# A change to a kernel

A Trainium2 kernel in raw Bass. Each change is traced through the code before it is run; then its result is given, and at the end why.

## The inputs

From the reference program:

~~~python
kernel_name = 'mk_gnn_resnorm_d1_gnn_r8_827ac8'
_drawn_inputs = setup_inputs
def setup_inputs(seed: int=0):
    np.random.seed(seed)
    _w = jnp.asarray
    def _rec_inputs():
        import jax
        import jax.numpy as jnp
        _gk = jax.random.key(seed)
        x = -0.000202 + 1 * jax.random.normal(jax.random.fold_in(_gk, 1), (12500, 64), jnp.float32)
        src = jax.random.randint(jax.random.fold_in(_gk, 2), (200000,), 0, 12500, jnp.int32)
        dst = jnp.minimum((12500 * jax.random.uniform(jax.random.fold_in(_gk, 3), (200000,)) ** 2.0).astype(jnp.int32), 99999)
        _o = jnp.argsort(dst, stable=True)
        src = src[_o]
        dst = dst[_o]
        edge_attr_41 = -0.000138925 + 0.999911 * jax.random.normal(jax.random.fold_in(_gk, 12), (200000, 41), jnp.float32)
        return (x, src, dst, edge_attr_41)
    x, src, dst, edge_attr_41 = _rec_inputs()
    def _L0_gnn_setup():
        import jax, jax.numpy as jnp
        import numpy as np
        N_NODES = 12500
        N_EDGES = 150000
        NODE_F = 64
        EDGE_F = 41
        EPS = 1e-05
        def _bn(x, gamma, beta):
            m = x.mean(axis=0)
            v = x.var(axis=0)
            return gamma * (x - m) * jax.lax.rsqrt(v + EPS) + beta
        key = jax.random.key(seed)
        ks = jax.random.split(key, 12)
        cat = 2 * NODE_F + EDGE_F
        return {'node_feats': jax.random.normal(ks[0], (N_NODES, NODE_F), dtype=jnp.float32), 'edge_feats': jax.random.normal(ks[1], (N_EDGES, EDGE_F), dtype=jnp.float32), 'src': jax.random.randint(ks[2], (N_EDGES,), 0, N_NODES, dtype=jnp.int32), 'dst': jax.random.randint(ks[3], (N_EDGES,), 0, N_NODES, dtype=jnp.int32), 'W1': jax.random.normal(ks[4], (NODE_F, cat), dtype=jnp.float32) / np.sqrt(cat), 'b1': jnp.zeros((NODE_F,), dtype=jnp.float32), 'W2': jax.random.normal(ks[5], (NODE_F, cat), dtype=jnp.float32) / np.sqrt(cat), 'b2': jnp.zeros((NODE_F,), dtype=jnp.float32), 'g1': jnp.ones((NODE_F,), dtype=jnp.float32), 'bt1': jnp.zeros((NODE_F,), dtype=jnp.float32), 'g2': jnp.ones((NODE_F,), dtype=jnp.float32), 'bt2': jnp.zeros((NODE_F,), dtype=jnp.float32), 'g3': jnp.ones((NODE_F,), dtype=jnp.float32), 'bt3': jnp.zeros((NODE_F,), dtype=jnp.float32)}
    _L0_gnn_all = _L0_gnn_setup()
    _L0_gnn_in = {k: v for k, v in _L0_gnn_all.items() if k in ('W1', 'b1', 'W2', 'b2', 'g1', 'bt1', 'g2', 'bt2', 'g3', 'bt3')}
    del _L0_gnn_all
    return {'x': x, 'src': src, 'dst': dst, 'edge_attr_41': edge_attr_41, 'L0_gnn_W1': _L0_gnn_in['W1'], 'L0_gnn_b1': _L0_gnn_in['b1'], 'L0_gnn_W2': _L0_gnn_in['W2'], 'L0_gnn_b2': _L0_gnn_in['b2'], 'L0_gnn_g1': _L0_gnn_in['g1'], 'L0_gnn_bt1': _L0_gnn_in['bt1'], 'L0_gnn_g2': _L0_gnn_in['g2'], 'L0_gnn_bt2': _L0_gnn_in['bt2'], 'L0_gnn_g3': _L0_gnn_in['g3'], 'L0_gnn_bt3': _L0_gnn_in['bt3']}
def setup_inputs(seed=0):
    import zlib
    import numpy as np
    out = dict(_drawn_inputs(seed))
    spreads = {'L0_gnn_b1': (0.0, 2.0),
     'L0_gnn_b2': (0.0, 0.1),
     'L0_gnn_g1': (1.0, 0.6),
     'L0_gnn_bt1': (0.0, 0.8),
     'L0_gnn_g2': (1.0, 0.6),
     'L0_gnn_bt2': (0.0, 2.0),
     'L0_gnn_g3': (1.0, 0.2),
     'L0_gnn_bt3': (0.0, 0.1)}
    factors = {}
    for name, (base, spread) in spreads.items():
        noise = np.random.default_rng([zlib.crc32(name.encode()), seed]).standard_normal(out[name].shape)
        drawn = base * np.exp(spread * noise) if base else spread * noise
        out[name] = jnp.asarray(drawn.astype(out[name].dtype))
    for name, factor in factors.items():
        out[name] = (out[name] * factor).astype(out[name].dtype)
    return out
~~~

## The kernel

This version passes the check below. Parts that the changes do not touch are left out, as marked.

~~~python
import numpy as np
import concourse.bass as bass
from concourse import mybir
from contextlib import ExitStack
F32 = mybir.dt.float32
I32 = mybir.dt.int32
ALU = mybir.AluOpType
ACT = mybir.ActivationFunctionType
AX = mybir.AxisListType
N_NODES, N_EDGES, F, EDGE_F = 12500, 200000, 64, 41
EPS = 1e-5
P = 128
HALF = 512
TILES = HALF // P
GROUPS = N_EDGES // (2 * HALF)
CHUNK = 3
CHUNKS = GROUPS // CHUNK
T_HALF = (N_EDGES - GROUPS * 2 * HALF) // 2
T_P = 80
T_TILES = T_HALF // T_P
# ... lines 21 to 25 left out
WIN = 84
# ... lines 27 to 38 left out
        self.half, self.tile, self.tiles = half, tile, half // tile
FULL, RAGGED = Halves(HALF, P), Halves(T_HALF, T_P)
def after(eng, sem, count):
    if isinstance(count, int) and count <= 0:
        return
    eng.wait_ge(sem, count)
def rounds(eng, total, slots, body):
    for s in range(slots):
        body(s, s, 0)
    turns = total // slots
# ... lines 49 to 55 left out
        self.c, self.slot, self.turn = c, slot, turn
        ragged = isinstance(c, int) and c == CHUNKS
        self.size, self.groups = (RAGGED, 1) if ragged else (FULL, CHUNK)
    def cols(self, buf):
        return buf[:] if self.size is FULL else buf[:, 0, 0:self.size.half]
def pipeline(eng, slots, lag, body):
# ... lines 62 to 68 left out
    turns = CHUNKS // slots
    for t in range(3 * slots):
        step(t, t % slots, t // slots)
    with eng.Fori(3, turns) as i:
        for s in range(slots):
            step(i * slots + s, s, i)
    for t in range(turns * slots, CHUNKS + 1 + lag):
        step(t, t % slots, t // slots)
def build(nc, xt, x_nodes, src_t, src_r, dst_t, dst_r, dst_h, dst_hr, e_main,
          x, w_dst, w_src, w_edges, norms, out):
    ctx = ExitStack()
    with ctx:
        def dram(name, shape, dt=F32):
            return nc.dram_tensor(name, shape, dt, kind="Internal").ap()
        q_table = dram("q_table", [N_PAD, F])
        p_table = dram("p_table", [N_PAD, F])
        dst_f = dram("dst_f", [1, N_EDGES])
        base_f = dram("base_f", [1, HALVES])
        base_i = dram("base_i", [1, HALVES], I32)
        reach = dram("reach", [1, HALVES])
        edge_mem = dram("edge_mem", [GROUPS, P, HALF])
        near_mem = dram("near_mem", [GROUPS, P, TILES * WIN])
        edge_mem_r = dram("edge_mem_r", [P, T_HALF])
        def keep(name, shape, dt=F32):
            return ctx.enter_context(nc.sbuf_tensor(name, shape, dt))
        def sem(name):
            return ctx.enter_context(nc.semaphore(name))
        def chunk_of(c):
            return edge_mem[bass.ds(c * CHUNK, CHUNK)].rearrange("k p w -> p k w")
        ident = keep("ident", [P, P])
        fold = keep("fold", [P, P])
        base_s = keep("base_s", [1, HALVES], I32)
        base_c = keep("base_c", [1, CHUNKS + 1, 8], I32)
        flag = keep("flag", [1, 1], I32)
        beyond = keep("beyond", [1, 1])
        flag3 = keep("flag3", [1, 1], I32)
        rel = keep("rel", [P, GROUPS, 2 * TILES])
        rel_r = keep("rel_r", [T_P, 2 * T_TILES])
        dst_tf = keep("dst_tf", [P, GROUPS, 2 * TILES])
        dst_rf = keep("dst_rf", [T_P, 2 * T_TILES])
# ... lines 109 to 116 left out
        C_SLOTS = 12
        chunks = ctx.enter_context(ExitStack())
        s_all = chunks.enter_context(nc.sbuf_tensor("s_all", [P, C_SLOTS, CHUNK, HALF], F32))
        s_in = [s_all[:, s] for s in range(C_SLOTS)]
# ... lines 121 to 125 left out
        MORE = len(READY) - EARLY
        early = [agg[:, n * CHUNK * HALF:(n + 1) * CHUNK * HALF].rearrange("p (k w) -> p k w", k=CHUNK) for n in range(EARLY)]
        stage = ExitStack()
        with stage:
            def sb(name, shape, dt=F32):
                return stage.enter_context(nc.sbuf_tensor(name, shape, dt))
            S = 4
# ... lines 133 to 139 stand in the diff
            hot = [into_pair[s // 2][0:WIN, s % 2] for s in range(S)]
            e_in = [into_pair[s][WIN:WIN + E_ROWS] for s in range(2)]
            q_in = [with_w[s][0:Q_ROWS] for s in range(S)]
            d_in = sb("d_in", [WIN, 2, 2, HALF])
            near_pair = [sb(f"near_one{s}", [P, 2, TILES, WIN]) for s in range(2)]
            base_all = sb("base_all", [P, HALVES])
            z_pair = [sb(f"z_sb{s}", [P, 2, HALF]) for s in range(2)]
            z_sb = [z_pair[s // 2][:, s % 2] for s in range(S)]
            with_w_all = sb("with_w_all", [P, F])
            qw_in = with_w_all[0:WIN]
            w_both = sb("w_both", [P, 2, P])
            w_q, w_rows = w_both[:, 0], w_both[:, 1]
            stats = sb("stats", [P, GROUPS + 1, 6])
            x_in = [agg[:, n * PAIRS * P:(n + 1) * PAIRS * P].rearrange("p (b w) -> p b w", b=PAIRS) for n in range(BLOCKS)]
            in_sums, in_slots = agg[:, BLOCKS * PAIRS * P:], s_all[:, 7:].rearrange("p s k w -> p (s k w)")
            wide = PAIRS * 2 * P
            both_out = [(in_sums if n < 3 else in_slots)[:, n % 3 * wide:(n % 3 + 1) * wide] if n < 6 else in_slots[:, 3 * wide:4 * wide] for n in range(BLOCKS)]
            both_out = [block.rearrange("p (b k w) -> p b k w", b=PAIRS, k=2) for block in both_out]
            dst_hi = s_all[0:D_ROWS, 0:2].rearrange("p s k w -> p (s k) w")[:, 0:D_HALVES].bitcast(I32)
            dst_hf = s_all[0:D_ROWS, 2:4].rearrange("p s k w -> p (s k) w")[:, 0:D_HALVES]
# ... lines 160 to 168 stand in the diff
            low_r = sb("low_r", [2, 3, 1])
            low_i = sb("low_i", [D_ROWS, D_HALVES], I32)
            low_ri = sb("low_ri", [2, 1], I32)
            reach_row = sb("reach_row", [1, HALVES])
            farthest = sb("farthest", [1, 1])
            iota_p = sb("iota_p", [P, 1])
            win_col = sb("win_col", [P, WINDOWS])
            z_ps = [stage.enter_context(nc.psum_tensor(f"z_ps{s}", [P, HALF], F32)) for s in range(2)]
            xg_ps = [stage.enter_context(nc.psum_tensor(f"xg_ps{s}", [P, HALF], F32)) for s in range(3)]
            node_ps = stage.enter_context(nc.psum_tensor("node_ps", [P, HALF], F32))
            node_col = node_ps[:, 0:HALVES]
            q_ps = [stage.enter_context(nc.psum_tensor(f"q_ps{s}", [P, 4, 2 * F], F32)) for s in range(2)]
            both_ps = [bank.rearrange("p (b k w) -> p b k w", b=2, k=2) for bank in
                       (q_ps[0][:].rearrange("p b w -> p (b w)"), q_ps[1][:].rearrange("p b w -> p (b w)"), z_ps[0][:], z_ps[1][:])]
            xg_ps.append(q_ps[0][:].rearrange("p b w -> p (b w)"))
# ... lines 184 to 193 left out
            dst_cast, lows, bases_out, bases_in, flag_set = (sem(n) for n in ("dst_cast", "lows", "bases_out", "bases_in", "flag_set"))
            made, masks, prep = sem("made"), sem("masks"), sem("prep")
            loaded = [sem(f"loaded{s}") for s in range(2)]
            d_loaded = sem("d_loaded")
            q_low, q_high = ([sem(f"{n}{s}") for s in range(S)] for n in ("q_low", "q_high"))
            gathered = [sem(f"gathered{s}") for s in range(S)]
            ahead = [sem(f"ahead{s}") for s in range(S)]
# ... lines 201 to 207 stand in the diff
            aggr, paired, rooted, bn1_steps = sem("aggr"), sem("paired"), sem("rooted"), sem("bn1_steps")
            R_SLOT, R_TURN = GROUPS % S, GROUPS // S
            FETCH_AT = (GROUPS // S * S - 32) // 2
            COUNTED = GROUPS // S * S - S
            summary = stats[:, COUNTED - 1, 3:6]
            late_stats = stats[:].rearrange("p g k -> p (g k)")[:, COUNTED * 6 - 3:]
            summed_up = sem("summed_up")
            def is_ahead(g):
                return isinstance(g, int) and S <= g < 2 * S
            blk = stage.enter_context(nc.Block())
            @blk.sync
            def _(sp):
# ... lines 220 to 226 left out
                sp.dma_start(dst_tri, dst_r).then_inc(tiles_in, 16)
                sp.wait_ge(dst_cast, 2)
# ... lines 229 to 240 left out
                def fetch_ahead(n):
                    c = READY[n] if n < EARLY else GATED[n - EARLY]
                    last = ((c + 1) * CHUNK - 1) // 2
# ... lines 244 to 250 left out
                def spread_dst(j):
                    after(sp, hot_ready, j * 2)
                    if isinstance(j, int) and j == PAIRS_OF - 1:
                        sp.dma_start(d_in[:, 0], dst_f[:, j * 4 * HALF:MAIN].rearrange("a (h w) -> a h w", h=2).partition_broadcast(WIN)
# ... lines 255 to 257 left out
                    else:
                        sp.dma_start(d_in[:].rearrange("p q h w -> p (q h w)"), dst_f[:, bass.ds(j * 4 * HALF, 4 * HALF)].partition_broadcast(WIN)
                                     ).then_inc(d_loaded, 16)
                def four_bases(i):
                    _, bases = nc.values_load_multi_w_load_instructions(
                        base_s[:, bass.ds(i * 2 * S, 2 * S)], engines=[mybir.EngineType.SP], min_val=0, max_val=N_PAD - WIN,
                        skip_runtime_bounds_check_because="the bases are clipped to this range where they are made")
                    return bases
                def load(j, s, bases, general):
                    if isinstance(j, int) and FETCH_AT <= j and 2 * (j - FETCH_AT) < EARLY + C_SLOTS:
# ... lines 268 to 270 left out
                    if not isinstance(j, int) or j >= 2:
                        store_near(j - 2, s)
                        sp.wait_ge(e_copied, j * 2 - 2)
                    elif j == 0:
                        sp.wait_ge(ones_set, 2)
                    sp.dma_start(e_in[s], e_main[bass.ds(j, 1)].rearrange("a r q h w -> (a r) q h w")).then_inc(loaded[s], 16)
                    if not general:
                        for q in range(2):
                            sp.dma_start(q_in[2 * s + q][:, 0, :], q_table[bass.ds(bases[4 * s + 2 * q], Q_ROWS), :]).then_inc(q_low[2 * s + q], 16)
                    if general:
                        for q in range(2):
                            with sp.Fori(0, WINDOWS) as w:
                                sp.wait_ge(win_used, (j * 2 + q) * WINDOWS + w + 1)
                                sp.dma_start(qw_in[:], q_table[bass.ds(w * WIN, WIN), :]).then_inc(win_loaded, 16)
                def all_groups(general):
                    if general:
# ... lines 287 to 309 left out
                    all_groups(False)
                with sp.Else():
                    all_groups(True)
                sp.nop()
            @blk.gpsimd
            def _(gp):
# ... lines 316 to 322 stand in the diff
                        for h in range(2):
                            place = h * size.tiles + t
                            which = lists[:, place:place + 1]
                            gp.indirect_dma_start(out=to[0:size.tile, t, h, :], out_offset=None, in_=table,
                                                  in_offset=bass.IndirectOffsetOnAxis(ap=which, axis=0)).then_inc(done, 16)
                for t in (ident, fold):
                    gp.memset(t[:], 0.0).then_inc(masks, 1)
                gp.iota(iota_row[:], [[1, WIN]], base=0, channel_multiplier=0, allow_small_or_imprecise_dtypes=True).then_inc(made, 1)
                gp.iota(iota_p[:], [[0, 1]], base=0, channel_multiplier=1, allow_small_or_imprecise_dtypes=True).then_inc(made, 1)
                gp.iota(win_col[:], [[WIN, WINDOWS]], base=0, channel_multiplier=1, allow_small_or_imprecise_dtypes=True).then_inc(made, 1)
                for n, (t, off) in enumerate(((ident, 0), (fold, 0), (fold, -F), (fold, F))):
                    gp.wait_ge(masks, 2 + n)
# ... lines 335 to 349 stand in the diff
                    pe.wait_ge(x_loaded[n], 16)
                    for i, part in enumerate(PARTS_OF_BLOCK):
                        after(pe, v_copied if i % 2 else p_copied, (n - 1) * 2 + i // 2 + 1)
# ... lines 353 to 358 stand in the diff
                pe.wait_ge(masks, 6)
                def window(to, s, w, which, height, first, last):
# ... lines 361 to 378 stand in the diff
                        window(to, s, w, lambda h: with_w_all, P, True, False).then_inc(win_used, 1)
                        with pe.Fori(1, WINDOWS - 1) as k:
                            pe.wait_ge(win_loaded, (g * WINDOWS + k + 1) * 16)
                            pe.wait_ge(win_hot, g * WINDOWS + k + 1)
                            window(to, s, w, lambda h: with_w_all, WIN, False, False).then_inc(win_used, 1)
                        pe.wait_ge(win_loaded, (g + 1) * WINDOWS * 16)
# ... lines 385 to 424 stand in the diff
                spread = pe.value_load(flag[:], min_val=0, max_val=1)
                with pe.If(spread < 1):
                    all_groups(False)
                with pe.Else():
                    pe.sem_inc(win_used, 1)
                    all_groups(True)
            @blk.scalar
            def _(act):
                act.dma_start(w_rows, w_src).then_inc(w_in2, 16)
                act.dma_start(src_idx_r[:], src_r).then_inc(w_in2, 16)
                act.dma_start(gb[:], norms).then_inc(w_in2, 16)
# ... lines 436 to 441 stand in the diff
                        part = PARTS_OF_BLOCK[i]
                        act.wait_ge(projected, n * B_PARTS + i + 1)
                        act.activation(both_out[n][:, part], both_ps[i][:, 0:part.stop - part.start], ACT.Copy).then_inc(p_copied, 1)
                    act.wait_ge(v_copied, 2 * n + 2)
# ... lines 446 to 457 stand in the diff
                    act.activation(z_sb[s][:, 0:size.half], z_ps[s % 2][:, 0:size.half], ACT.Copy).then_inc(e_copied, 1)
                def store_pair(j, s):
                    act.wait_ge(z_copied, j * 2 + 2)
                    act.dma_start(edge_mem[bass.ds(j * 2, 2)].rearrange("k p w -> p k w"), z_pair[s][:]).then_inc(z_stored[s], 16)
                def four_bases(i):
                    _, bases = nc.values_load_multi_w_load_instructions(
                        base_s[:, bass.ds(i * 2 * S, 2 * S)], engines=[mybir.EngineType.Activation], min_val=0, max_val=N_PAD - WIN,
                        skip_runtime_bounds_check_because="the bases are clipped to this range where they are made")
                    return bases
                def load_q(s, turn, bases):
                    after(act, q_high[s], 16 * turn)
                    act.dma_start(q_in[s][:, 1, :], q_table[bass.ds(bases[2 * s + 1], Q_ROWS), :]).then_inc(q_high[s], 16)
                def four(i):
# ... lines 471 to 478 stand in the diff
                            store_pair(i * 2 + s // 2 - 1, (s // 2 - 1) % 2)
                act.wait_ge(bases_in, 3 * 16)
                act.wait_ge(q_stored, 16 * BLOCKS)
                bases = four_bases(0)
                for s in range(S):
                    load_q(s, 0, bases)
                for i in range(R_TURN):
                    four(i)
                for g in range(R_TURN * S, GROUPS):
                    copy_z(g, g % S, R_TURN, FULL)
                    if g % 2 == 0:
                        store_pair(g // 2 - 1, (g // 2 - 1) % 2)
                act.wait_ge(z_copied, GROUPS)
                act.dma_start(edge_mem[GROUPS - 1], z_sb[(GROUPS - 1) % S]).then_inc(z_stored[R_SLOT // 2], 16)
                copy_z(GROUPS, R_SLOT, R_TURN, RAGGED)
                act.wait_ge(z_copied, GROUPS + 1)
                act.dma_start(edge_mem_r, z_sb[R_SLOT][:, 0:T_HALF]).then_inc(z_stored[R_SLOT // 2], 16)
                for s in range(S):
                    act.wait_ge(q_high[s], 16 * (R_TURN + 1))
                act.preload_act_table_set("sqrt_and_others")
                for s in range(2):
                    act.wait_ge(z_stored[s], 16 * ((PAIRS_OF - s + 1) // 2 + (s == R_SLOT // 2)))
# ... lines 501 to 504 left out
            def _(v):
# ... lines 506 to 508 left out
                v.tensor_copy(dst_hf, dst_hi).then_inc(dst_cast, 1)
                v.tensor_copy(dst_rrf[:], dst_ri[:]).then_inc(dst_cast, 1)
                v.wait_ge(dst_cast, 2)
# ... lines 512 to 522 left out
                v.sem_inc(lows, 1)
# ... lines 524 to 539 left out
                v.tensor_copy(dst_rf[:], dst_tri).then_inc(tiles_cast, 1)
                v.wait_ge(tiles_cast, 2)
                v.tensor_tensor(rel[:].rearrange("p g (h t) -> p g h t", h=2), dst_tf[:].rearrange("p g (h t) -> p g h t", h=2),
                                base_all[:, 0:2 * GROUPS].rearrange("p (g h a) -> p g h a", h=2, a=1).broadcast_to([P, GROUPS, 2, TILES]),
                                ALU.subtract).then_inc(places_made, 1)
                v.tensor_tensor(rel_r[:].rearrange("p (h t) -> p h t", h=2), dst_rf[:].rearrange("p (h t) -> p h t", h=2),
                                base_all[0:T_P, 2 * GROUPS:].rearrange("p (h a) -> p h a", a=1).broadcast_to([T_P, 2, T_TILES]),
# ... lines 547 to 549 left out
                def near_of(j, s, turn):
                    if isinstance(j, int) and j == PAIRS_OF - 1:
                        to, places, shape = near_pair[s][:, 0], rel[:, GROUPS - 1:GROUPS, 0:TILES], [P, TILES, WIN]
                        places = places.rearrange("p k (t a) -> p (k t) a", a=1)
                        row = iota_ps.rearrange("p (a n) -> p a n", a=1)
                    else:
                        to, places, shape = near_pair[s][:], rel[:, bass.ds(j * 2, 2), 0:TILES], [P, 2, TILES, WIN]
                        places = places.rearrange("p k (t a) -> p k t a", a=1)
                        row = iota_ps.rearrange("p (a b n) -> p a b n", a=1, b=1)
                    after(v, near_stored[s], 16 * turn)
                    v.tensor_tensor(to, row.broadcast_to(shape), places.broadcast_to(shape), ALU.is_equal).then_inc(near_made, 1)
                def make_hot(g, s, turn, size, general):
                    if s % 2 == 0:
                        v.wait_ge(d_loaded, 32 * turn + 16 * (s // 2) + (32 if isinstance(g, int) and g == GROUPS - 1 else 16))
                    if not general:
                        shape = [WIN, 2, size.half]
                        v.tensor_tensor(hot[s][:, :, 0:size.half], d_in[:, s % 2, :, 0:size.half],
                                        node_col[0:WIN, bass.ds(g * 2, 2)].rearrange("p (h a) -> p h a", a=1).broadcast_to(shape),
                                        ALU.is_equal).then_inc(hot_ready, 1)
                    else:
                        v.sem_inc(bumps, 1)
                        with v.Fori(0, WINDOWS) as k:
                            v.wait_ge(win_used, g * WINDOWS + k + 1)
                            for h in range(2):
                                hots = v.tensor_scalar(hot[s][:, h, 0:size.half], d_in[:, s % 2, h, 0:size.half],
                                                       win_col[0:WIN, bass.ds(k, 1)], None, ALU.is_equal)
                            hots.then_inc(win_hot, 1)
                        v.wait_ge(win_hot, g * WINDOWS + WINDOWS)
                        v.sem_inc(hot_ready, 1)
                def group(g, s, turn, size, general):
                    lead = 1 if general else 2
                    if isinstance(g, int) and g + lead == GROUPS:
                        make_hot(GROUPS, R_SLOT, R_TURN, RAGGED, general)
                    elif not isinstance(g, int) or g + lead < GROUPS:
# ... lines 584 to 593 stand in the diff
                    if s % 2 == 1 and size is FULL:
                        near_of(turn * 2 + s // 2, s // 2, turn)
                    elif isinstance(g, int) and g == GROUPS - 1:
                        near_of(PAIRS_OF - 1, s // 2, turn)
                def all_groups(general):
                    make_hot(0, 0, 0, FULL, general)
                    if not general:
                        make_hot(1, 1, 0, FULL, False)
                    for g in range(2 * S):
                        group(g, g % S, g // S, FULL, general)
                    with v.Fori(2, GROUPS // S - 1) as i:
                        for s in range(S):
                            group(i * S + s, s, i, FULL, general)
                    v.wait_ge(z_counted, COUNTED)
                    v.bn_aggr(tmp[:, 10:12], stats[:, 0:COUNTED, :]).then_inc(summed_up, 1)
                    v.wait_ge(summed_up, 1)
                    v.tensor_scalar(summary[:, 0:1], tmp[:, 10:11], 0.0, float(COUNTED * HALF), ALU.mult, ALU.add).then_inc(summed_up, 1)
                    v.tensor_copy(summary[:, 1:2], tmp[:, 10:11]).then_inc(summed_up, 1)
                    v.tensor_scalar(summary[:, 2:3], tmp[:, 11:12], float(COUNTED * HALF), None, ALU.mult).then_inc(summed_up, 1)
                    for g in range(COUNTED, GROUPS):
                        group(g, g % S, g // S, FULL, general)
                    group(GROUPS, R_SLOT, R_TURN, RAGGED, general)
                    v.wait_ge(summed_up, 4)
                    norm_coefficients(v, late_stats, z_counted, GROUPS + 1, gb[:, 0:1], gb[:, 1:2], bn1,
# ... lines 618 to 627 left out
        with stage:
            def sb(name, shape, dt=F32):
                return stage.enter_context(nc.sbuf_tensor(name, shape, dt))
            s_buf_r = sb("s_buf_r", [P, T_HALF])
            more_pair = [sb(f"more{n}", [P, 2 * CHUNK, HALF]) for n in range(MORE // 2)]
            more = [more_pair[n // 2][:, n % 2 * CHUNK:(n % 2 + 1) * CHUNK] for n in range(MORE)]
# ... lines 634 to 653 left out
            def _(sp):
                def load(n, c, s, turn):
                    if n < S:
                        return
                    after(sp, s_counted, FIRST + n - S + 1)
# ... lines 659 to 675 left out
            def _(act):
                for n in range(EARLY):
                    act.activation(early[n], early[n], ACT.Sigmoid, scale=bn1[:, 0:1], bias=bn1[:, 1:2]).then_inc(gated, 1)
                for n in range(MORE):
                    if n % 2 == 0:
                        act.wait_ge(more_loaded[n // 2], 16)
                    act.activation(more[n], more[n], ACT.Sigmoid, scale=bn1[:, 0:1], bias=bn1[:, 1:2]).then_inc(gated, 1)
# ... lines 683 to 692 left out
            def _(gp):
                gp.memset(ones_col[:], 1.0).then_inc(ones_set, 1)
                gp.tensor_copy(base_c[:, 0:CHUNKS, 0:2 * CHUNK], base_s[:, 0:2 * GROUPS].rearrange("a (c j) -> a c j", c=CHUNKS))
                gp.tensor_copy(base_c[:, CHUNKS, 0:2], base_s[:, 2 * GROUPS:])
                gp.wait_ge(s_counted, EARLY)
                gp.wait_ge(s_kept, 16 * EARLY)
# ... lines 699 to 739 left out
        with stage:
            def sb(name, shape, dt=F32):
                return stage.enter_context(nc.sbuf_tensor(name, shape, dt))
            H = 6
# ... lines 744 to 752 left out
            turn_ps = [stage.enter_context(nc.psum_tensor(f"turn_ps{s}", [P, CHUNK, TILES, P], F32)) for s in range(2)]
# ... lines 754 to 781 left out
            def _(sp):
                def step(back, general):
                    m = back(0)
                    if m and not here(m):
                        after(sp, h_ready, m.c - S + 1)
                        sp.dma_start(m.cols(s_in[m.slot]), chunk_of(m.c) if m.size is FULL else edge_mem_r).then_inc(z_loaded[m.slot], 16)
                    m = back(S)
                    if m and m.size is FULL and not general:
                        after(sp, summed, (m.c - 1) * CHUNK)
                        sp.dma_start(near_by_half[m.slot % 2][:, :, 0].rearrange("p k t n -> p k (t n)"),
                                     near_mem[bass.ds(m.c * CHUNK, CHUNK)].rearrange("k p w -> p k w")).then_inc(near_loaded[m.slot % 2], 16)
                by_path(sp, S, step)
            @blk.scalar
            def _(act):
                def gate(m):
                    act.wait_ge(z_loaded[m.slot], 16 * m.turn + 16 * loads_so_far[m.slot])
                    act.activation(m.cols(s_in[m.slot]), m.cols(s_in[m.slot]), ACT.Sigmoid, scale=bn1[:, 0:1], bias=bn1[:, 1:2]).then_inc(gated, 1)
                def raise_chunk(m, general):
                    if not ready(m):
                        act.wait_ge(gated, GATED.index(m.c) + 1)
                    elif not here(m):
                        act.wait_ge(z_loaded[m.slot], 16 * m.turn + 16 * loads_so_far[m.slot])
                    after(act, h_turned, (m.c - H + 1) * CHUNK)
                    act.activation(m.cols(h_buf[m.slot % H]), m.cols(s_in[m.slot]), ACT.Exp, scale=bn2[:, 0:1], bias=bn2[:, 1:2]).then_inc(raised, 1)
# ... lines 806 to 809 left out
                def log_chunk(m, general):
                    act.wait_ge(capped if general else raised, m.c + 1)
                    act.activation(m.cols(h_buf[m.slot % H]), m.cols(h_buf[m.slot % H]), ACT.Ln, bias=1.0).then_inc(logged, 1)
# ... lines 813 to 831 left out
            def _(gp):
                gp.iota(win_start[:], [[WIN, WINDOWS]], base=0, channel_multiplier=0, allow_small_or_imprecise_dtypes=True).then_inc(cleared, 1)
                def step(back, general):
                    if m := back(1):
                        gp.wait_ge(maxed if general else logged, m.c + 1)
                        gp.tensor_tensor(m.cols(h_buf[m.slot % H]), m.cols(h_buf[m.slot % H]), m.cols(s_in[m.slot]), ALU.mult).then_inc(h_ready, 1)
                by_path(gp, 1, step)
            @blk.tensor
            def _(pe):
                def window_sums(m, k, hots):
                    n = m.size
                    for t in range(n.tiles):
                        for h in range(2):
                            mm = pe.matmul(sum_of(k, h), h_rows[m.slot % 2][0:n.tile, k, t, h * F:(h + 1) * F],
                                           hots[0:n.tile, h * n.tiles + t, :], start=(t == 0), stop=(t == n.tiles - 1))
                    return mm
                def step(back, general):
                    if m := back(2):
                        pe.wait_ge(h_ready, m.c + 1)
                        after(pe, rows_ready, m.c - 1)
                        for k in range(m.groups):
                            for t in range(m.size.tiles):
                                mm = pe.transpose(turn_ps[m.slot % 2][0:m.size.tile, k, t, :], h_buf[m.slot % H][:, k, t * m.size.tile:(t + 1) * m.size.tile], ident[:])
                            mm.then_inc(h_turned, 1)
                    if m := back(3):
                        if not general:
                            pe.wait_ge(near_ready, m.c + 1)
                            if m.size is FULL:
                                pe.wait_ge(near_loaded[m.slot % 2], 16 * (m.turn * (S // 2) + m.slot // 2 + 1))
                        pe.wait_ge(rows_ready, m.c + 1)
                        for k in range(m.groups):
                            g = m.c * CHUNK + k
                            if not general:
# ... lines 865 to 867 left out
                                window_sums(m, k, near[m.slot % 2][:, 2 * TILES * k:2 * TILES * (k + 1)]).then_inc(summed, 1)
                            else:
                                pe.sem_inc(bumps, 1)
# ... lines 871 to 874 left out
                                pe.sem_inc(summed, 1)
                by_path(pe, 3, step)
            @blk.vector
            def _(v):
                def equal(hots, places):
                    shape = list(hots.shape)
                    n = len(shape) - 2
                    row, at = iota_ps[0:shape[0], :], places
                    row = row.rearrange("p (a n) -> p a n", a=1) if n == 1 else row.rearrange("p (a b n) -> p a b n", a=1, b=1)
                    at = at.rearrange("p (j a) -> p j a", a=1) if n == 1 else at.rearrange("p k (j a) -> p k j a", a=1)
# ... lines 885 to 892 left out
                def copy_rows(m):
                    if m:
                        v.wait_ge(h_turned, m.c * CHUNK + m.groups)
                        after(v, summed, (m.c - 1) * CHUNK)
                        if m.size is FULL:
                            v.tensor_copy(h_rows[m.slot % 2][:], turn_ps[m.slot % 2][:]).then_inc(rows_ready, 1)
                        else:
                            v.tensor_copy(h_rows[m.slot % 2][0:T_P, 0, 0:T_TILES], turn_ps[m.slot % 2][0:T_P, 0, 0:T_TILES]).then_inc(rows_ready, 1)
                def add_chunk(m, bases):
                    if m:
                        v.wait_ge(summed, m.c * CHUNK + m.groups)
# ... lines 904 to 914 left out
                def all_plain():
# ... lines 916 to 918 left out
                    for t in range(CHUNKS + 3):
                        sums, soon, rows = chunk(t - 2), chunk(t - 1), chunk(t)
                        add_chunk(sums, bases)
                        if m := rows:
                            after(v, summed, (m.c - 1) * CHUNK)
                            if m.size is RAGGED:
                                equal(near[m.slot % 2][0:T_P, 0:2 * T_TILES, :], rel_r[:]).then_inc(near_ready, 1)
                            else:
                                equal(near_by_half[m.slot % 2][:, :, 1], rel[:, m.c * CHUNK:(m.c + 1) * CHUNK, TILES:]).then_inc(near_ready, 1)
                        copy_rows(rows)
                        bases = bases_of(soon) if soon else None
                def step_general(back):
                    if m := back(1):
                        v.wait_ge(logged, m.c + 1)
                        v.wait_ge(lined, m.c + 1)
                        v.tensor_tensor(m.cols(h_buf[m.slot % H]), m.cols(h_buf[m.slot % H]), m.cols(lin), ALU.max).then_inc(maxed, 1)
                    copy_rows(back(2))
                    if m := back(3):
                        part = win_rel[0:m.size.tile, 0:2 * m.size.tiles]
                        for k in range(m.groups):
                            g = m.c * CHUNK + k
                            with v.Fori(0, WINDOWS) as w:
# ... lines 941 to 944 left out
                                equal(near_w[0:m.size.tile, 0:2 * m.size.tiles, :], part).then_inc(win_near, 1)
# ... lines 946 to 948 left out
                    if m := back(0):
                        v.wait_ge(raised, m.c + 1)
                        v.tensor_scalar(m.cols(h_buf[m.slot % H]), m.cols(h_buf[m.slot % H]), EXP_CAP, None, ALU.min).then_inc(capped, 1)
# ... lines 952 to 957 left out
                with v.Else():
                    v.sem_inc(win_added, 1)
# ... lines 960 to 963 left out
        with stage:
            def sb(name, shape, dt=F32):
                return stage.enter_context(nc.sbuf_tensor(name, shape, dt))
# ... lines 967 to 987 left out
            y_ps = [stage.enter_context(nc.psum_tensor(f"y_ps{s}", [P, 512], F32)) for s in range(S)]
# ... lines 989 to 1009 left out
            def _(gp):
                gp.memset(eps[:], EPS).then_inc(averages, 1)
                gp.memset(average[:], 0.0).then_inc(averages, 1)
                gp.wait_ge(averages, 2)
                for h in range(2):
                    lanes = slice(h * F, (h + 1) * F)
                    gp.memset(average[lanes, lanes], 1.0 / F).then_inc(averages, 1)
                gp.wait_ge(averages, 4)
                gp.tensor_tensor(centre[:], ident[:], average[:], ALU.subtract).then_inc(centres, 1)
                gp.wait_ge(centres, 1)
                gp.tensor_tensor(centre_x[:], centre[:], centre[:], ALU.add).then_inc(centres, 1)
                def finish(n):
                    if n % 2 == 1:
                        return
                    gp.wait_ge(divided, n + 1)
                    gp.wait_ge(refined, n + 1)
                    gp.tensor_tensor(y[:, PARTS[n]], y[:, PARTS[n]], refine[n % V][:, 0:width(n)], ALU.mult).then_inc(normed[0], 1)
                for n in range(N):
                    part = inv_dev[n % S][:, 0:width(n)]
                    gp.wait_ge(inverted, n + 1)
                    if n >= V:
                        gp.wait_ge(normed[(n - V) % 2], (n - V) // 2 + 1)
                    gp.tensor_tensor(refine[n % V][:, 0:width(n)], part, part, ALU.mult).then_inc(inv_squared, 1)
# ... lines 1033 to 1036 left out
            def _(pe):
                for n in range(N):
                    after(pe, f_counted, n - S + 1)
                    after(pe, f_copied, n - S + 1)
                    for h in range(2):
                        mm = pe.matmul(y_ps[n % S][h * F:(h + 1) * F, 0:width(n)], fold[:, 0:F],
                                       agg[:, h * N_HALF + PARTS[n].start:h * N_HALF + PARTS[n].stop], start=True, stop=True)
                    mm.then_inc(folded, 1)
# ... lines 1045 to 1067 left out
            def _(act):
                for n in range(N):
                    act.wait_ge(folded, n + 1)
                    act.wait_ge(f_counted, n + 1)
                    act.activation(total[:, PARTS[n]], y_ps[n % S][:, 0:width(n)], ACT.Copy).then_inc(f_copied, 1)
# ... lines 1073 to 1127 left out
def norm_coefficients(v, stats, counted, count, gamma, beta, coef, tmp, pair, aggr, paired, rooted, steps):
# ... lines 1129 to 1135 left out
    v.sem_inc(aggr, 1)
# ... lines 1137 to 1141 left out
    v.sem_inc(aggr, 1)
    v.wait_ge(paired, 2)
    step(v.tensor_scalar(tmp[:, 6:7], pair[:, 1:2], 0.5, EPS, ALU.mult, ALU.add))
    v.sem_inc(aggr, 1)
# ... lines 1146 to 1196 left out
~~~

## The check

Each version is built for the chip and then run in the instruction-level simulator with its race detector on. The run must end, and the outputs must be finite and agree with the reference within bounds. A version can fail by a data race, a semaphore race, a deadlock, NaN or inf, wrong values, a read of memory that it has not written, or a refusal by the build. The simulator fills memory that was never written with NaN and refuses most reads of bytes that still belong to an earlier tile.

## Change 1, to the kernel above

~~~diff
--- before.py
+++ after.py
@@ -133,7 +133,6 @@
             src_idx = sb("src_idx", [P, GROUPS, 2 * TILES], I32)
             src_idx_r = sb("src_idx_r", [T_P, 2 * T_TILES], I32)
             rows = [sb(f"rows{s}", [P, TILES, 2, F]) for s in range(S)]
-            xg = [s_all[:, 2 * s + 1, 2] for s in range(2)]
             into_pair = [sb(f"into_z{s}", [P, 2, 2, HALF]) for s in range(2)]
             into_z = [into_pair[s // 2][:, s % 2] for s in range(S)]
             with_w = [sb(f"with_w{s}", [P, 2, F]) for s in range(S)]
@@ -160,9 +159,14 @@
             n_places = GROUPS * 2 * TILES
             dst_ti = s_all[:, 4:6].rearrange("p s k w -> p (s k w)")[:, 0:n_places].bitcast(I32).rearrange("p (g j) -> p g j", g=GROUPS)
             more = s_all[:, 4:7].rearrange("p s k w -> p (s k w)")
-            rows_ahead = [more[:, at:at + TILES * 2 * F].rearrange("p (t h f) -> p t h f", t=TILES, h=2)
-                          for at in (n_places, n_places + HALF, 2 * CHUNK * HALF + P, 2 * CHUNK * HALF + P + HALF)]
-            dst_tri = s_all[0:T_P, 6, 0, 0:2 * T_TILES].bitcast(I32)
+            dst_tri = more[0:T_P, n_places:n_places + 2 * T_TILES].bitcast(I32)
+            beside = [more[:, at:at + HALF] for at in range(n_places + 8, n_places + 8 + 5 * HALF, HALF)]
+            rows_ahead = [slot.rearrange("p (t h f) -> p t h f", t=TILES, h=2) for slot in beside[0:S]]
+            X_GROUPS = 2 * S
+            xg = [s_all[:, g // CHUNK, g % CHUNK] for g in range(6)] + [s_all[:, 3, 2], beside[S]]
+            TURN_AFTER_BLOCK = {1: (0,), 2: (1,), 3: (2,), 4: (3,), 6: (4, 5)}
+            TURN_BEFORE_Z = {0: 6, 2: 7, 4: 8, 5: 9, 6: 10, 7: 11, 9: 12, 10: 13, 11: 14, 13: 15, 14: 16, 16: 17, 17: 18}
+            TURNED_BEFORE = 1 + max(TURN_BEFORE_Z.values())
             dst_ri = sb("dst_ri", [2, 1, T_HALF], I32)
             dst_rrf = sb("dst_rrf", [2, 1, T_HALF])
             low = sb("low", [D_ROWS, 3, D_HALVES])
@@ -201,7 +205,7 @@
             z_stored = [sem(f"z_stored{s}") for s in range(2)]
             turned, xg_ready, hot_ready = (
                 sem(n) for n in ("turned", "xg_ready", "hot_ready"))
-            z_ready, z_copied, z_counted = sem("z_ready"), sem("z_copied"), sem("z_counted")
+            z_copied, z_counted = sem("z_copied"), sem("z_counted")
             e_ready, e_copied = sem("e_ready"), sem("e_copied")
             z_ahead = sem("z_ahead")
             win_loaded, win_hot, win_used = sem("win_loaded"), sem("win_hot"), sem("win_used")
@@ -316,7 +320,7 @@
                 def gather(g, size, table):
                     s = g % S
                     if g >= 2 * S:
-                        gp.wait_ge(z_ready, g - (2 * S if g < 3 * S else S) + 1)
+                        gp.wait_ge(turned, g - (2 * S if g < 3 * S else S) + 1)
                     to, done = (rows_ahead[s], ahead[s]) if is_ahead(g) else (rows[s], gathered[s])
                     lists = src_idx[:, g, :] if size is FULL else src_idx_r[:]
                     for t in range(size.tiles):
@@ -335,15 +339,37 @@
                     gp.affine_select(out=t[:], in_=t[:], compare_op=ALU.not_equal, fill=1.0, base=off,
                                      pattern=[[-1, P]], channel_multiplier=1).then_inc(masks, 1)
                 gp.wait_ge(src_in, 16)
-                for g in range(S):
+                for g in range(X_GROUPS):
                     gather(g, FULL, x)
                 gp.wait_ge(p_stored, 16 * BLOCKS)
-                for g in range(S, GROUPS):
+                for g in range(X_GROUPS, GROUPS):
                     gather(g, FULL, p_table)
                 gp.wait_ge(w_in2, (4 + S) * 16)
                 gather(GROUPS, RAGGED, p_table)
             @blk.tensor
             def _(pe):
+                def turn_x(g):
+                    if g < S:
+                        pe.wait_ge(gathered[g], 2 * TILES * 16)
+                    else:
+                        pe.wait_ge(ahead[g - S], 2 * TILES * 16)
+                    if g == 0:
+                        pe.wait_ge(masks, 6)
+                    after(pe, xg_ready, g - 2)
+                    for t in range(TILES):
+                        mm = pe.transpose(xg_ps[g % 3][:, t * P:(t + 1) * P],
+                                          (rows_ahead if g >= S else rows)[g % S][:, t, :, :].rearrange("p h f -> p (h f)"), ident[:])
+                    mm.then_inc(turned, 1)
+                def turn(g, s, turns, size):
+                    lists = turns - (0 if isinstance(g, int) and g < S else 1)
+                    pe.wait_ge(gathered[s], lists * 2 * TILES * 16 + 2 * size.tiles * 16)
+                    if isinstance(g, int) and g < X_GROUPS + S:
+                        pe.wait_ge(xg_ready, X_GROUPS)
+                    after(pe, z_copied, g - S + 1)
+                    for t in range(size.tiles):
+                        mm = pe.transpose(xg_ps[s][:, t * size.tile:(t + 1) * size.tile],
+                                          rows[s][0:size.tile, t, :, :].rearrange("p h f -> p (h f)"), ident[0:size.tile, 0:size.tile])
+                    mm.then_inc(turned, 1)
                 pe.wait_ge(w_in, 16)
                 pe.wait_ge(w_in2, (4 + S) * 16)
                 for n in range(BLOCKS):
@@ -353,6 +379,8 @@
                         for b in range(part.start, part.stop):
                             mm = pe.matmul(both_ps[i][:, b - part.start], x_in[n][:, b, :], w_both[:], start=True, stop=True)
                         mm.then_inc(projected, 1)
+                    for g in TURN_AFTER_BLOCK.get(n, ()):
+                        turn_x(g)
                 pe.wait_ge(v_copied, 2 * BLOCKS)
                 pe.wait_ge(p_copied, 2 * BLOCKS)
                 pe.wait_ge(made, 3)
@@ -361,18 +389,18 @@
                     for h in range(2):
                         mm = pe.matmul(to[h * F:(h + 1) * F, 0:w], which(h)[0:height], into_z[s][0:height, h, 0:w], start=first, stop=last)
                     return mm
-                def group(g, s, turn, size, general):
+                def z_of(g, s, turns, size, general):
                     w = size.half
                     to = z_ps[s % 2]
-                    alone = not (isinstance(g, int) and g < S)
+                    alone = not (isinstance(g, int) and g < X_GROUPS)
                     after(pe, e_copied, g - 1)
                     if s % 2 == 0:
-                        pe.wait_ge(loaded[s // 2], 16 * turn + 16)
+                        pe.wait_ge(loaded[s // 2], 16 * turns + 16)
                     if not general:
-                        pe.wait_ge(q_low[s], 16 * turn + 16)
-                        pe.wait_ge(q_high[s], 16 * turn + 16)
+                        pe.wait_ge(q_low[s], 16 * turns + 16)
+                        pe.wait_ge(q_high[s], 16 * turns + 16)
                         pe.wait_ge(hot_ready, g + 1)
-                        window(to, s, w, lambda h: with_w[s][:, h, :], P, True, alone).then_inc(e_ready, 1)
+                        window(to, s, w, lambda h: with_w[s][:, h, :], P, True, alone).then_inc(e_ready if alone else win_used, 1)
                     else:
                         pe.wait_ge(win_loaded, (g * WINDOWS + 1) * 16)
                         pe.wait_ge(win_hot, g * WINDOWS + 1)
@@ -385,40 +413,36 @@
                         pe.wait_ge(win_hot, (g + 1) * WINDOWS)
                         window(to, s, w, lambda h: with_w_all, WIN, False, alone).then_inc(win_used, 1)
                         pe.wait_ge(win_used, (g + 1) * WINDOWS + 1)
-                        pe.sem_inc(e_ready, 1)
-                    if is_ahead(g):
-                        pe.wait_ge(ahead[s], 2 * TILES * 16)
-                    else:
-                        lists = turn - (0 if isinstance(g, int) and g < S else 1)
-                        pe.wait_ge(gathered[s], lists * 2 * TILES * 16 + 2 * size.tiles * 16)
-                    def edges(t):
-                        return (rows_ahead if is_ahead(g) else rows)[s][0:size.tile, t, :, :].rearrange("p h f -> p (h f)")
-                    eye = ident[0:size.tile, 0:size.tile]
-                    if isinstance(g, int) and g < S:
-                        after(pe, xg_ready, g - 1)
-                        for t in range(size.tiles):
-                            mm = pe.transpose(xg_ps[s][:, t * size.tile:(t + 1) * size.tile], edges(t), eye)
-                        mm.then_inc(turned, 1)
+                        if alone:
+                            pe.sem_inc(e_ready, 1)
+                    if not alone:
                         pe.wait_ge(xg_ready, g + 1)
-                        mm = pe.matmul(to[:, 0:w], w_rows, xg[s % 2][:, 0:w], start=False, stop=True)
-                    else:
-                        after(pe, z_copied, g - S + 1)
-                        for t in range(size.tiles):
-                            mm = pe.transpose(xg_ps[s][:, t * size.tile:(t + 1) * size.tile], edges(t), eye)
-                    mm.then_inc(z_ready, 1)
+                        pe.matmul(to[:, 0:w], w_rows, xg[g][:, 0:w], start=False, stop=True).then_inc(e_ready, 1)
                 def all_groups(general):
                     if general:
-                        for g in range(2 * S):
-                            group(g, g % S, g // S, FULL, True)
+                        for g in range(X_GROUPS):
+                            if TURN_BEFORE_Z.get(g, X_GROUPS) < X_GROUPS:
+                                turn_x(TURN_BEFORE_Z[g])
+                            z_of(g, g % S, g // S, FULL, True)
                         with pe.Fori(2, R_TURN) as i:
                             for s in range(S):
-                                group(i * S + s, s, i, FULL, True)
+                                z_of(i * S + s, s, i, FULL, True)
+                                turn(i * S + s, s, i, FULL)
                         for g in range(R_TURN * S, GROUPS):
-                            group(g, g % S, R_TURN, FULL, True)
+                            z_of(g, g % S, R_TURN, FULL, True)
+                            turn(g, g % S, R_TURN, FULL)
                     else:
                         for g in range(GROUPS):
-                            group(g, g % S, g // S, FULL, False)
-                    group(GROUPS, R_SLOT, R_TURN, RAGGED, general)
+                            soon = TURN_BEFORE_Z.get(g)
+                            if soon is not None and soon < X_GROUPS:
+                                turn_x(soon)
+                            elif soon is not None:
+                                turn(soon, soon % S, soon // S, FULL)
+                            z_of(g, g % S, g // S, FULL, False)
+                            if g >= TURNED_BEFORE:
+                                turn(g, g % S, g // S, FULL)
+                    z_of(GROUPS, R_SLOT, R_TURN, RAGGED, general)
+                    turn(GROUPS, R_SLOT, R_TURN, RAGGED)
                     pe.wait_ge(z_copied, GROUPS + 1)
                     pair_sums(pe, fold, tmp, pair, aggr, paired)
                 pe.wait_ge(flag_set, 1)
@@ -436,6 +460,11 @@
                 for s in range(S):
                     act.dma_start(with_w[s][Q_ROWS:], w_edges).then_inc(w_in2, 16)
                 act.dma_start(with_w_all[WIN:], w_edges[WIN - Q_ROWS:, 0, :]).then_inc(w_in2, 16)
+                def copy_x(g):
+                    act.wait_ge(turned, g + 1)
+                    if g == 0:
+                        act.wait_ge(dst_cast, 2)
+                    act.activation(xg[g], xg_ps[g % 3][:], ACT.Copy).then_inc(xg_ready, 1)
                 q_view, p_view = (table.rearrange("(p n b h) f -> n p b (h f)", p=P, b=PAIRS, h=2) for table in (q_table, p_table))
                 for n in range(BLOCKS):
                     for i in (0, 2):
@@ -446,12 +475,10 @@
                     act.wait_ge(p_copied, 2 * n + 2)
                     act.dma_start(q_view[n], both_out[n][:, :, 0]).then_inc(q_stored, 16)
                     act.dma_start(p_view[n], both_out[n][:, :, 1]).then_inc(p_stored, 16)
-                def copy_rows(g, s, size):
-                    act.wait_ge(turned, g + 1)
-                    after(act, z_ready, g - 1)
-                    act.activation(xg[s % 2][:, 0:size.half], xg_ps[s][:, 0:size.half], ACT.Copy).then_inc(xg_ready, 1)
+                    for g in TURN_AFTER_BLOCK.get(n, ()):
+                        copy_x(g)
                 def copy_z(g, s, turn, size):
-                    act.wait_ge(z_ready if isinstance(g, int) and g < S else e_ready, g + 1)
+                    act.wait_ge(e_ready, g + 1)
                     after(act, z_counted, g - S + 1)
                     if s % 2 == 0:
                         after(act, z_stored[s // 2], 16 * turn)
@@ -471,8 +498,8 @@
                     bases = four_bases(i + 1)
                     for s in range(S):
                         g = i * S + s
-                        if isinstance(i, int) and i == 0:
-                            copy_rows(g, s, FULL)
+                        if TURN_BEFORE_Z.get(g, X_GROUPS) < X_GROUPS:
+                            copy_x(TURN_BEFORE_Z[g])
                         copy_z(g, s, i, FULL)
                         load_q(s, i + 1, bases)
                         if s % 2 == 0 and not (isinstance(i, int) and g < 2):
@@ -584,10 +611,10 @@
                         make_hot(g + lead, (s + lead) % S, turn + (s + lead) // S, FULL, general)
                     v.wait_ge(e_copied, g + 1)
                     z, part = z_sb[s][:, 0:size.half], slice(0, size.half)
-                    if isinstance(g, int) and g < S:
+                    if isinstance(g, int) and g < X_GROUPS:
                         v.sem_inc(z_copied, 1)
                     else:
-                        v.wait_ge(z_ready, g + 1)
+                        v.wait_ge(turned, g + 1)
                         v.tensor_tensor(z, z, xg_ps[s][:, part], ALU.add).then_inc(z_copied, 1)
                     v.wait_ge(z_copied, g + 1)
                     v.bn_stats(stats[:, bass.ds(g, 1), :].rearrange("p a k -> p (a k)"), z_sb[s][:, 0:size.half]).then_inc(z_counted, 1)
~~~

### Trace

1. Hunks in order.
 - `xg` as two slots is removed.
 - `rows_ahead` and `dst_tri` are repacked inside `s_all[:, 4:7]`. A new `xg` has eight blocks. `X_GROUPS = 8` and the tables `TURN_AFTER_BLOCK` and `TURN_BEFORE_Z` appear.
 - `z_ready` is dropped, and `gather` waits on `turned` instead.
 - Pool gathers eight groups from `x` rather than four, before `p_stored`.
 - PE `group` is split into `turn_x`, `turn` and `z_of`. Some turns move between projection blocks or ahead of other groups' z.
 - PE `all_groups` is reordered.
 - ACT `copy_rows` becomes `copy_x`, and `copy_z` waits on `e_ready` alone.
 - Vector `group` uses `X_GROUPS` and `turned`.

2. Sizes: GROUPS = 200000 // 1024 = 195, S = 4, TILES = 4, HALF = 512, CHUNK = 3, so `n_places` = 1560 and one slot is 1536 columns. `more` has 4608 columns. `dst_ti` takes 0..1560, `dst_tri` 1560..1564, and `beside` takes five blocks over 1568..4128. `in_slots` starts at slot 7. Nothing here overlaps, and the end is inside 4608.

3. Does `xg` overlay live data? `xg[0..5]` fills slots 0 and 1, where `dst_hi` lives. Its last printed reader is `v.tensor_copy(dst_hf, dst_hi).then_inc(dst_cast, 1)`, and `copy_x(0)` waits `dst_cast` 2. `xg[6]` is `s_all[:, 3, 2]`, a block the old `xg` already used beside `dst_hf`. `xg[7]` is `beside[4]`, which no gather writes. The value of `D_HALVES` is left out. The old `xg[1]` was this very block, although it was written later than some of the prep, so the exact margin is not visible.

4. PSUM during projection: `both_ps` occupies `q_ps[0..1]` and `z_ps[0..1]`, while `turn_x` uses `xg_ps[g % 3]`, three separate banks. Reuse of a bank at g needs copy g-3, and `after(pe, xg_ready, g - 2)` asks for exactly that many copies. Each transpose has 128 partitions and 128 columns of fp32, the same shape as before.

5. Can PE and ACT block each other in the blocks? PE runs block 1 and then `turn_x(0)`, which needs `gathered[0]` ≥ 128 and `masks` 6. Pool produces both without PE. ACT stores block 1 and then waits `turned` 1. PE's block 2 needs `p_copied` 3 and 4, which ACT gave before that wait. For block 6, `turn_x(4)` needs `xg_ready` 2 and `turn_x(5)` needs 3, and copies 0..2 follow blocks 1..3. This prologue advances.

6. Gather reuse: for g = 8 the wait is `turned` ≥ 1, after `turn_x(0)` read `rows[0]`. For g = 12 it is `turned` ≥ 9, after `turn(8)`. The count in `turn(8)` is lists = 2 - 1 = 1, so `gathered[0]` ≥ 256. Group 0 gave 128, group 4 went to `ahead[0]`, and group 8 gives 128. The counts agree.

7. The plain PE loop, first trips. At g = 0, `turn_x(6)` needs `xg_ready` 4 and makes `turned` 7. ACT's `copy_x(6)` sits before `copy_z(0)`, so it matches. `z_of(0)` runs the window into `z_ps[0]`, increments `win_used`, waits `xg_ready` 1, and adds the `xg[0]` product, so `e_ready` = 1. No plain-path wait printed uses `win_used`. g = 1 gives `e_ready` 2. At g = 2, `turn_x(7)` needs `xg_ready` 5 and makes `turned` 8. g = 2 and g = 3 leave `e_ready` at 4.

8. Trip g = 4: `TURN_BEFORE_Z.get(4)` is 8, so PE calls `turn(8, 0, 2, FULL)` before `z_of(4)`. It waits `gathered[0]` 256 and, because 8 < 12, `xg_ready` 8. ACT reaches `copy_x(7)` at its own g = 2, after `copy_z(0)` and `copy_z(1)`, whose `e_ready` values exist. Both waits are met.

9. The next line in `turn` is not in an else branch: `after(pe, z_copied, g - S + 1)`. For g = 8 the count is 8 - 4 + 1 = 5, and `after` emits `wait_ge` for any positive integer. Who makes `z_copied` 5? The only printed increments are in vector's `group`: `v.sem_inc(z_copied, 1)` for g < 8, otherwise the add. Each group gives one, in order, so groups 0..3 give 4 and group 4 gives the fifth.

10. Before its `z_copied` increment, Vector group 4 executes `v.wait_ge(e_copied, g + 1)`, that is 5. ACT's fifth `e_copied` is `copy_z(4)`, which waits `act.wait_ge(e_ready, g + 1)`, also 5. PE's fifth `e_ready` is the final matmul of `z_of(4)`. That call is later in PE's own program than `turn(8)`. PE therefore waits for `z_copied` 5 while holding back the only work that leads to it.

11. Could another order break the cycle? The wait is in PE's stream, and the work behind it cannot pass it. The Trainium skill's TensorE page says only LDWEIGHTS is pulled ahead, while matmuls stay in program order. No other engine increments `e_ready`, and vector cannot skip its `e_copied` wait. The cycle does not depend on timing.

12. Is this path taken? It is the `spread < 1` branch. The dst values are sorted draws of 12500·u², with lowest density near 200000 / 25000 = 8 edges per node. A half of 512 edges then spans about 64 nodes, under WIN = 84. The plain branch is the expected one. The general branch calls `turn` after `z_of` for the same group and so would not meet this cycle.

13. Remaining trips: entries 5:9, 6:10 and 7:11 ask for 6, 7 and 8 with only 5, 6 and 7 groups done, the same defect. Entry 9:12 asks for 9, and groups 0..8 are done by then. From g = 19 the turn follows its own z. The fault is confined to groups 8..11.

14. Ranking: repacking, bank reuse and gather counts close on printed lines. What remains uncertain is the unseen `D_HALVES`. The cycle PE `turn(8)` → `z_copied` 5 → `e_copied` 5 → `e_ready` 5 → `z_of(4)` stops every schedule of the plain path. The expected outcome is a deadlock.

Verdict before the run: it deadlocks (chance of passing: 3 in 100).

### Result

The version deadlocked.

~~~text
DeadlockException: Deadlock detected!
simulate(): machine quiescent with 13 timeline(s) still parked — deadlock:
  Core 0: PE waits for DVE, DVE waits for ACT, ACT waits for PE.
  The program has branches, so an instruction said to be still to come may never run.
  Core 0: PE is stuck at I-8662 (Matmult, kernel.py:370): z_copied (Sem157) is 4 and must be >= 5. DVE I-14715 (EventSemaphore, just before kernel.py:620) would add 1, but DVE is stuck at it; 35 more instructions would add to it.
  Core 0: DVE is stuck at I-14715 (EventSemaphore, just before kernel.py:620): e_copied (Sem160) is 4 and must be >= 5. ACT I-11820 (Activation, kernel.py:485) would add 1, but comes 1 instruction after I-11819, where ACT is stuck; 191 more instructions would add to it.
  Core 0: ACT is stuck at I-11819 (EventSemaphore, just before kernel.py:485): e_ready (Sem159) is 4 and must be >= 5. PE I-8674 (Matmult, kernel.py:420) would add 1, but comes 8 instructions after I-8662, where PE is stuck; 207 more instructions would add to it.
  Core 0: SP is stuck at I-202 (DMACopy, kernel.py:263): hot_ready (Sem156) is 7 and must be >= 8. DVE I-14718 (TensorTensor, kernel.py:593) would add 1, but comes 2 instructions after I-147
~~~

## Trying a fix

Steps 8 to 10 already found this fault: PE I-8662 holds `z_copied` 4 of 5, DVE `e_copied` 4 of 5, ACT `e_ready` 4 of 5. SP at `hot_ready` 7 of 8 follows; its text is cut. For g = 8..11, `xg_ready` 8 alone frees the banks.

~~~diff
--- before.py
+++ after.py
@@ -366,5 +366,6 @@
                     if isinstance(g, int) and g < X_GROUPS + S:
                         pe.wait_ge(xg_ready, X_GROUPS)
-                    after(pe, z_copied, g - S + 1)
+                    else:
+                        after(pe, z_copied, g - S + 1)
                     for t in range(size.tiles):
                         mm = pe.transpose(xg_ps[s][:, t * size.tile:(t + 1) * size.tile],
~~~

Groups 4..7 never read `xg_ps` on the Vector engine, so turns 8..11 follow only ACT's eight copies. From group 12 the wait stays: `turn(12)` asks for 9 before `z_of(9)`, and later entries ask for no more than is done. Symbolic groups of the general branch keep it too. The left-out extent of `dst_hi` and other early users of `s_all` could still hide a race. That risk looks modest. Chance of passing: 86 in 100.

The patched version passed the check.

The run confirms that the plain branch ends and agrees with the reference; it does not exercise the general branch, and it was not run on a chip. The patch cures the fault and gives up no needed order and no part of the change; no other place needs mending. The try's "follow only ACT's eight copies" is false for `xg_ps[3]`, which is `q_ps[0]`: no `turn_x` uses it, ACT's projection copies read it, and PE's earlier wait for `p_copied` 2 * BLOCKS frees it.

## Why change 1 failed

The deciding rule is in the code: a wait must not need work later in its own stream. The Trainium skill's TensorE page says MATMULs start in program order, so a chip would hang too; not run. In the passing kernel, `group` incremented `e_ready` for the same g before this wait, so the needed z already existed.

The trace in hindsight. The forecast was right, by the real cause. Step 9 decided it by computing the count and finding only four earlier groups; steps 10 and 11 closed the cycle, and both hold. The recount of step 13 also holds: 5:9, 6:10 and 7:11 ask 6, 7 and 8 with 5, 6 and 7 groups done, and 9:12 asks 9 with 9 done.

Step 3 left `D_HALVES` open because its line is left out; the failing run stops too early to settle everything, but the patched version passes with the same layout. Step 12 inferred the plain branch from the input density, as the flag's making is left out; the stall fits that branch, since the general one calls `turn` for group 8 after `z_of` for group 8.

To carry over. When a software-pipelining change hoists a stage ahead of earlier groups' work on the same engine, recompute each wait count carried along and check that none needs an increment that depends on work now later in that stream.
